# A change to a kernel

A Trainium2 kernel in raw Bass. Each change is traced through the code before it is run; then its result is given, and at the end why.

## The inputs

From the reference program:

~~~python
kernel_name = 'mk_prb_d1_jaxref_r4_92fa31'
~~~

The reference program's inputs, by name, type and shape:

~~~text
L0_attn_x: float32 [2, 1024, 512]
L0_attn_Wq: float32 [512, 512]
L0_attn_Wk: float32 [512, 512]
L0_attn_Wv: float32 [512, 512]
L0_attn_Wo: float32 [512, 512]
L0_ffn_router_weight: float32 [8, 512]
L0_ffn_e_score_correction_bias: float32 [8]
L0_ffn_gate_w: float32 [8, 352, 512]
L0_ffn_up_w: float32 [8, 352, 512]
L0_ffn_down_w: float32 [8, 512, 352]
L0_ffn_shared_gate_w: float32 [704, 512]
L0_ffn_shared_up_w: float32 [704, 512]
L0_ffn_shared_down_w: float32 [512, 704]
~~~

## The kernel

This version passes the check below. Parts that the changes do not touch are left out, as marked.

~~~python
import concourse.bass as bass
from concourse import mybir
from contextlib import ExitStack
F32 = mybir.dt.float32
F32R = mybir.dt.float32r
BF16 = mybir.dt.bfloat16
I32 = mybir.dt.int32
ALU = mybir.AluOpType
ACT = mybir.ActivationFunctionType
AX = mybir.AxisListType
B, S, D = 2, 1024, 512
T = B * S
H, DK = 16, 32
P = 128
NT = T // P
KC = D // P
TBW = 512
NTB = T // TBW
E, F = 8, 352
NSH = 2
NST = (2 * T + E * (P - 1)) // P
NSLOT = NST * P
FCH = [(0, 128), (128, 128), (256, 96)]
# ... lines 24 to 27 left out
def wait(eng, sem, value):
    if not (isinstance(value, int) and value <= 0):
        eng.wait_ge(sem, value)
def pipeline(eng, count, unroll, stages, back=0):
    deepest = max(lag for lag, _ in stages)
    first = max(1, -(-(deepest + back) // unroll))
    last = count // unroll
    def step(i, c):
        for lag, stage in stages:
            turn, at = divmod(c - lag, unroll)
            if isinstance(i, int):
                if 0 <= unroll * (i + turn) + at < count:
                    stage(i + turn, at)
            else:
                stage(i + turn, at)
    for i in range(min(first, last)):
        for c in range(unroll):
            step(i, c)
    if last > first:
        with eng.Fori(first, last) as i:
            for c in range(unroll):
                step(i, c)
    for c in range(count - unroll * last + deepest):
        step(last + c // unroll, c % unroll)
def moe_attention_kernel(nc, x, wqk, wv, wo, router, bias, gate, up, down, sgate, sup, sdown, out):
    qk_hi = nc.dram_tensor("qk_hi", [2 * D, T], F32, kind="Internal").ap()
    qk_lo = nc.dram_tensor("qk_lo", [2 * D, T], F32, kind="Internal").ap()
    v_dram = nc.dram_tensor("v_rows", [P, NT, H, 2 * DK], F32, kind="Internal").ap()
    row_dram = nc.dram_tensor("max_rows", [2 * H, S], F32, kind="Internal").ap()
    xn_dram = nc.dram_tensor("xn_rows", [T + P, D], F32, kind="Internal").ap()
    slots_dram = nc.dram_tensor("slots", [NSLOT, 2], F32, kind="Internal").ap()
    with ExitStack() as ctx:
        ident = ctx.enter_context(nc.sbuf_tensor("ident", [P, P], F32))
        slot_of = ctx.enter_context(nc.sbuf_tensor("slot_of", [P, NT, 2], I32))
        entry = ctx.enter_context(nc.sbuf_tensor("entry", [P, NT, 2, 2], F32))
        slot_table = ctx.enter_context(nc.sbuf_tensor("slot_table", [P, NST, 2], F32))
        expert_of = ctx.enter_context(nc.sbuf_tensor("expert_of", [P, NST], I32))
        with nc.sbuf_tensor("xt_hi", [P, KC, T], F32R) as xt_hi, \
                nc.sbuf_tensor("xt_lo", [P, KC, T], F32R) as xt_lo:
            norm_phase(nc, x, wv, xt_hi, xt_lo, ident, v_dram, xn_dram, out)
# ... lines 68 to 78 stand in the diff
            attend_phase(nc, ident, qk_hi, qk_lo, v_dram, row_dram, gate, up, g_sb, u_sb, attended)
            with nc.sbuf_tensor("d_sb", [P, E * len(FCH), D], F32) as d_sb:
                out_phase(nc, wo, down, ident, attended, d_sb, out)
                routed_phase(nc, ident, g_sb, u_sb, d_sb, slot_table, expert_of, xn_dram, attended,
                             out)
def allocator(nc, ctx):
    def sbuf(name, shape, dt=F32):
        return ctx.enter_context(nc.sbuf_tensor(name, shape, dt))
    def psum(name, shape):
        return ctx.enter_context(nc.psum_tensor(name, shape, F32))
# ... lines 89 to 94 stand in the diff
        U = 4
        x_tile = sbuf("x_tile", [P, U, D])
        stats = sbuf("stats", [P, U, 6])
        moments = sbuf("moments", [P, U, 2])
# ... lines 99 to 101 left out
        xn = sbuf("xn", [P, U, D])
        zeros = sbuf("zeros", [P, D])
        tile_hi = sbuf("tile_hi", [P, U, KC, P], F32R)
        tile_lo = sbuf("tile_lo", [P, U, KC, P], F32R)
        wv_raw = sbuf("wv_raw", [P, KC, D])
        wv_hi = sbuf("wv_hi", [P, KC, D], F32R)
        wv_lo = sbuf("wv_lo", [P, KC, D], F32R)
        v_stage = sbuf("v_stage", [P, U, H, 2 * DK], F32R)
        ps_t = [psum(f"ps_t{n}", [P, KC, P]) for n in range(U)]
        ps_v = [psum(f"ps_v{n}", [P, D]) for n in range(U)]
        x_loaded = [sem(f"x_loaded{n}") for n in range(U)]
# ... lines 113 to 134 left out
        zeros_ready = sem("zeros_ready")
        zeros_stored = sem("zeros_stored")
        with nc.Block() as block:
            @block.sync
            def _(sp):
                def load(i, c):
                    t = U * i + c
                    if isinstance(i, int) and i == 0 and c == U - 1:
                        sp.dma_start(wv_raw[:, :, :], wv).then_inc(wv_loaded, 16)
                    wait(sp, xn_ready, t - U + 1)
                    sp.dma_start(x_tile[:, c, :], x[bass.ds(t * P, P), :]).then_inc(x_loaded[c], 16)
                def store_xn(i, c):
                    t = U * i + c
                    wait(sp, xn_ready, t + 1)
                    sp.dma_start(xn_dram[bass.ds(t * P, P), :], xn[:, c, :]).then_inc(xn_stored[c], 16)
                def store_v(i, c):
                    t = U * i + c
# ... lines 152 to 161 stand in the diff
                    sp.wait_ge(v_stored[n], 16 * (NT // U))
            @block.gpsimd
            def _(pool):
                nc.gpsimd.memset(ident[:, :], 0.0).then_inc(ident_zeroed, 1)
# ... lines 166 to 170 left out
            def _(dve):
                def normalize(i, c):
                    t = U * i + c
                    wait(dve, x_loaded[c], 16 * (i + 1))
# ... lines 175 to 179 left out
                    nc.vector.tensor_scalar(var_eps[:, c:c + 1], moments[:, c, 1:2], EPS, None,
                                            ALU.add).then_inc(var_ready, 1)
                def scale(i, c):
# ... lines 183 to 188 left out
                    nc.vector.tensor_scalar(xn[:, c, :], x_tile[:, c, :], moments[:, c, 0:1],
                                            rstd[:, c:c + 1], ALU.subtract,
                                            ALU.mult).then_inc(xn_ready, 1)
                def lo(i, c):
# ... lines 193 to 196 left out
                    nc.vector.tensor_tensor(tile_lo[:, c], ps_t[c][:, :, :], tile_hi[:, c].bitcast(F32),
                                            ALU.subtract).then_inc(lo_ready, 1)
                def save_lo(i, c):
                    t = U * i + c
                    wait(dve, lo_ready, t + 1)
                    nc.vector.tensor_copy(xt_lo[:, :, bass.ds(t * P, P)], tile_lo[:, c]
                                          ).then_inc(lo_saved, 1)
                def v_lo(i, c):
# ... lines 205 to 207 left out
                    nc.vector.tensor_tensor(v[:, :, DK:], ps_v[c][:, :].rearrange("p (h d) -> p h d", h=H),
                                            v[:, :, 0:DK].bitcast(F32),
                                            ALU.subtract).then_inc(v_lo_ready, 1)
                nc.vector.memset(zeros[:, :], 0.0).then_inc(zeros_ready, 1)
                def split_wv(i, c):
                    if isinstance(i, int) and i == 0 and c == 0:
                        dve.wait_ge(wv_hi_ready, 1)
                        nc.vector.tensor_tensor(wv_lo[:, :, :], wv_raw[:, :, :],
                                                wv_hi[:, :, :].bitcast(F32),
                                                ALU.subtract).then_inc(wv_lo_ready, 1)
                pipeline(dve, NT, U, [(0, normalize), (0, scale), (1, lo), (1, split_wv), (1, save_lo),
                                      (3, v_lo)])
            @block.scalar
            def _(act):
                def split_wv(i, c):
                    if isinstance(i, int) and i == 0 and c == 0:
                        act.wait_ge(wv_loaded, 16)
                        nc.scalar.activation(wv_hi[:, :, :], wv_raw[:, :, :],
                                             ACT.Copy).then_inc(wv_hi_ready, 1)
# ... lines 227 to 231 left out
                def hi(i, c):
# ... lines 233 to 236 left out
                    nc.scalar.activation(tile_hi[:, c], ps_t[c][:, :, :], ACT.Copy).then_inc(hi_ready, 1)
                def save_hi(i, c):
                    t = U * i + c
                    wait(act, hi_ready, t + 1)
                    nc.scalar.activation(xt_hi[:, :, bass.ds(t * P, P)], tile_hi[:, c],
                                         ACT.Copy).then_inc(hi_saved, 1)
                def v_hi(i, c):
# ... lines 244 to 246 left out
                    nc.scalar.activation(v_stage[:, c, :, 0:DK],
                                         ps_v[c][:, :].rearrange("p (h d) -> p h d", h=H),
                                         ACT.Copy).then_inc(v_hi_ready, 1)
                pipeline(act, NT, U, [(0, root), (1, hi), (1, split_wv), (1, save_hi), (3, v_hi)])
            @block.tensor
            def _(pe):
# ... lines 253 to 271 left out
                    last.then_inc(v_done, 1)
                def first_multiply(i, c):
                    if isinstance(i, int) and i == 0 and c == 0:
                        pe.wait_ge(wv_lo_ready, 1)
# ... lines 276 to 282 stand in the diff
        CH = 2 * D // P
        w_raw = sbuf("w_raw", [P, U, KC, P])
        w_hi = sbuf("w_hi", [P, U, KC, P], F32R)
        w_lo = sbuf("w_lo", [P, U, KC, P], F32R)
        stage_hi = sbuf("stage_hi", [P, U, T], F32R)
        stage_lo = sbuf("stage_lo", [P, U, T], F32R)
# ... lines 289 to 295 stand in the diff
        G = E // 2
        group = sbuf("group", [P, NT, G])
        beats = sbuf("beats", [P, NT, E])
        rank = sbuf("rank", [P, NT, E])
# ... lines 300 to 304 left out
        ps_q = [psum(f"ps_q{n}", [P, TBW]) for n in range(NTB)]
# ... lines 306 to 310 left out
        stored = [sem(f"stored{n}") for n in range(U)]
# ... lines 312 to 319 left out
        w_hi_ready = sem("w_hi_ready")
        w_lo_ready = sem("w_lo_ready")
        q_done = sem("q_done")
        q_hi_ready = sem("q_hi_ready")
# ... lines 324 to 329 stand in the diff
        ranks_done = sem("ranks_done")
        with nc.Block() as block:
            @block.sync
            def _(sp):
                sp.dma_start(r_raw[:, :, :], router).then_inc(r_loaded, 16)
                sp.dma_start(bias_b[:, 0, :], bias.rearrange("(a e) -> a e", a=1).broadcast_to([P, E])).then_inc(bias_loaded, 16)
                def load(i, c):
                    t = U * i + c
                    wait(sp, w_lo_ready, t - U + 1)
                    sp.dma_start(w_raw[:, c], wqk[bass.ds(t, 1)].rearrange("a p k m -> (a p) k m")
                                 ).then_inc(w_loaded[c], 16)
                def store(i, c):
                    t = U * i + c
# ... lines 343 to 349 stand in the diff
            def _(act):
                act.wait_ge(r_loaded, 16)
                nc.scalar.activation(r_hi[:, :, :], r_raw[:, :, :], ACT.Copy).then_inc(r_hi_ready, 1)
                for n in range(NTB):
                    act.wait_ge(logits_done, n + 1)
                    nc.scalar.activation(logits_t[:, n * TBW:(n + 1) * TBW], ps_r[0:E, :],
                                         ACT.Copy).then_inc(logits_copied, 1)
                act.wait_ge(logits_turned, 1)
                nc.scalar.activation(score[:, :, :], ps_s[:, :, :], ACT.Sigmoid).then_inc(score_ready, 1)
                def split(i, c):
                    t = U * i + c
                    wait(act, w_loaded[c], 16 * (i + 1))
                    wait(act, q_done, NTB * (t - U + 1))
                    nc.scalar.activation(w_hi[:, c], w_raw[:, c], ACT.Copy).then_inc(w_hi_ready, 1)
                def evacuate(i, c):
                    t = U * i + c
                    wait(act, stored[c], 32 * i)
                    for n in range(NTB):
                        wait(act, q_done, NTB * t + n + 1)
                        nc.scalar.activation(stage_hi[:, c, n * TBW:(n + 1) * TBW], ps_q[n][:, :],
                                             ACT.Copy).then_inc(q_hi_ready, 1)
                pipeline(act, CH, U, [(0, split), (1, evacuate)])
            @block.tensor
            def _(pe):
                pe.wait_ge(r_lo_ready, 1)
                for n in range(NTB):
                    pe.wait_ge(logits_copied, n) if n else None
                    j = 0
                    for k in range(KC):
                        for a, b in ((r_hi, xt_hi), (r_lo, xt_hi), (r_hi, xt_lo)):
# ... lines 380 to 384 left out
                pe.wait_ge(logits_copied, NTB)
                for t in range(NT):
                    last = nc.tensor.transpose(ps_s[:, t, :], logits_t[:, t * P:(t + 1) * P],
                                               ident[0:E, 0:E])
                last.then_inc(logits_turned, 1)
                def multiply(i, c):
                    t = U * i + c
                    wait(pe, w_lo_ready, t + 1)
                    for n in range(NTB):
                        wait(pe, q_lo_ready, NTB * (t - 1) + n + 1)
                        j = 0
                        for k in range(KC):
                            for a, b in ((w_hi, xt_hi), (w_lo, xt_hi), (w_hi, xt_lo)):
# ... lines 398 to 402 left out
                pipeline(pe, CH, U, [(0, multiply)])
# ... lines 404 to 417 left out
            def _(pool):
# ... lines 419 to 428 left out
                def top2(value, n, flag):
                    then(nc.gpsimd.memset(rank[:, :, 0:n], 0.0))
                    for e in range(n):
                        then(nc.gpsimd.tensor_tensor(
                            lead[:, :, 0:n], value[:, :, e:e + 1].broadcast_to([P, NT, n]),
                            value[:, :, 0:n], ALU.subtract))
# ... lines 435 to 439 left out
                        then(nc.gpsimd.tensor_tensor(rank[:, :, 0:n], rank[:, :, 0:n],
                                                     beats[:, :, 0:n], ALU.add))
# ... lines 442 to 444 left out
                then(nc.gpsimd.tensor_tensor(biased[:, :, :], score[:, :, :],
                                             bias_b[:, :, :].broadcast_to([P, NT, E]), ALU.add))
                pairs = biased[:, :, :].rearrange("p t (g j) -> p t g j", j=2)
                then(nc.gpsimd.tensor_tensor(group[:, :, :], pairs[:, :, :, 0], pairs[:, :, :, 1],
                                             ALU.add))
                top2(group, G, group[:, :, :])
                for j in range(2):
                    then(nc.gpsimd.tensor_tensor(pairs[:, :, :, j], pairs[:, :, :, j],
# ... lines 453 to 458 stand in the diff
                nc.vector.tensor_tensor(r_lo[:, :, :], r_raw[:, :, :], r_hi[:, :, :].bitcast(F32),
                                        ALU.subtract).then_inc(r_lo_ready, 1)
                def split(i, c):
                    t = U * i + c
                    wait(dve, w_hi_ready, t + 1)
                    nc.vector.tensor_tensor(w_lo[:, c], w_raw[:, c], w_hi[:, c].bitcast(F32),
                                            ALU.subtract).then_inc(w_lo_ready, 1)
                def evacuate(i, c):
                    t = U * i + c
                    for n in range(NTB):
                        cols = slice(n * TBW, (n + 1) * TBW)
                        wait(dve, q_hi_ready, NTB * t + n + 1)
                        nc.vector.tensor_tensor(stage_lo[:, c, cols], ps_q[n][:, :],
                                                stage_hi[:, c, cols].bitcast(F32),
                                                ALU.subtract).then_inc(q_lo_ready, 1)
                pipeline(dve, CH, U, [(0, split), (1, evacuate)])
# ... lines 475 to 480 left out
                then(nc.vector.tensor_tensor(weight[:, :, :], chosen[:, :, :], score[:, :, :],
                                             ALU.mult))
                then(nc.vector.reduce_sum(total[:, :], weight[:, :, :], AX.X))
                then(nc.vector.tensor_scalar(total[:, :], total[:, :], 1e-20, None, ALU.add))
                then(nc.vector.reciprocal(total[:, :], total[:, :]))
                then(nc.vector.tensor_scalar(total[:, :], total[:, :], ROUTE_SCALE, None, ALU.mult))
                then(nc.vector.tensor_tensor(
                    weight[:, :, :], weight[:, :, :],
                    total[:, :].rearrange("p (t a) -> p t a", a=1).broadcast_to([P, NT, E]), ALU.mult))
                dve.wait_ge(ranks_done, 1)
                then(nc.vector.tensor_copy(earlier_of[:, :, :], ps_rank[:, :, :]))
                then(nc.vector.tensor_copy(count_of[:, :, :], ps_count[:, :, :]))
def attend_phase(nc, ident, q_hi, q_lo, v_dram, row_dram, gate, up, g_sb, u_sb, attended):
    HS = 4
    NB = 12
    U = HS * NB
# ... lines 497 to 516 left out
    assert all(BLOCKS[n][1] == 0 for n in STARTS) and ENDS[1] == NB - 1
    ROWS_BEFORE = {n: (n + TURN - ROW - ROW_LATER) // NB + 1 for n in ENDS}
    TURNS_BEFORE = sum((ROW - n - TURN - 1 + ROW_LATER) // NB + 1 for n in ENDS)
    DIAGONAL = [n for n, (qb, kt) in enumerate(BLOCKS) if kt >= 4 * qb]
# ... lines 521 to 526 left out
    with ExitStack() as ctx:
        sbuf, psum, sem = allocator(nc, ctx)
# ... lines 529 to 581 left out
        with nc.Block() as block:
            @block.sync
            def _(sp):
                def load_head(i, c):
# ... lines 586 to 588 left out
                    for n, (q_src, k_src) in enumerate(((q_hi, q_hi), (q_hi, q_lo), (q_lo, q_hi))):
                        rows = slice(n * DK, (n + 1) * DK)
# ... lines 591 to 609 left out
            def _(pool):
# ... lines 611 to 619 left out
                def lo(i, c):
# ... lines 621 to 625 left out
                    nc.gpsimd.tensor_tensor(prob_lo[:, c % NP, 0:w], prob[:, c % NP, 0:w],
                                            prob_hi[:, c % NP, 0:w].bitcast(F32),
                                            ALU.subtract).then_inc(lo_pool, 1)
                pipeline(pool, STEPS, U, [(0, lo)])
            @block.scalar
            def _(act):
# ... lines 632 to 643 left out
                def load_row(i, c):
# ... lines 645 to 648 left out
                    act.dma_start(qs[ROWS:ROWS + 1, c // NB, :].bitcast(F32),
                                  row_dram[bass.ds(g, 1), :]).then_inc(row_loaded[c // NB], 16)
# ... lines 651 to 658 left out
                def hi(i, c):
# ... lines 660 to 665 left out
                    nc.scalar.activation(prob_hi[:, c % NP, 0:w], prob[:, c % NP, 0:w],
                                         ACT.Copy).then_inc(hi_act, 1)
                def copy_o(i, c):
# ... lines 669 to 675 left out
                    nc.scalar.activation(o_copy[:, half, :], ps_o[half][0:VW, :],
                                         ACT.Copy).then_inc(o_copied, 1)
# ... lines 678 to 680 left out
            def _(dve):
# ... lines 682 to 697 left out
                def lo(i, c):
# ... lines 699 to 703 left out
                    nc.vector.tensor_tensor(prob_lo[:, c % NP, 0:w], prob[:, c % NP, 0:w],
                                            prob_hi[:, c % NP, 0:w].bitcast(F32),
                                            ALU.subtract).then_inc(lo_dve, 1)
                def hi(i, c):
# ... lines 708 to 715 left out
                def normalize(i, c):
# ... lines 717 to 727 left out
                    nc.vector.tensor_tensor(o_sum[:, :, :], ps_ot[:, :, 0:DK], o_part[:, :, :],
                                            ALU.add).then_inc(sum_ready, 1)
# ... lines 730 to 737 left out
                pipeline(dve, STEPS, U, [(LO, lo), (HI, hi), (NORM, normalize), (0, maximum)])
            @block.tensor
            def _(pe):
# ... lines 741 to 800 left out
                def turn_o(i, c):
# ... lines 802 to 808 left out
                    rows = HS * i + c // NB + ROWS_BEFORE[n]
                    wait(pe, row_ready, min(rows, B * H) if isinstance(rows, int) else rows)
# ... lines 811 to 814 left out
                pipeline(pe, STEPS, U, [(AHEAD, score), (0, maximum), (VALUE, value), (TURN, turn_o),
                                        (ROW, turn_row)])
def out_phase(nc, wo, down, ident, attended, d_sb, out):
    with ExitStack() as ctx:
# ... lines 819 to 825 stand in the diff
        a_tile = work[:, U:2 * U, :]
        y_tile = sbuf("y_tile", [P, U, D])
        a_hi = sbuf("a_hi", [P, U, KC, P], F32R)
        a_lo = sbuf("a_lo", [P, U, KC, P], F32R)
        ps_t = [psum(f"ps_at{n}", [P, KC, P]) for n in range(U)]
# ... lines 831 to 837 stand in the diff
        tile_ready = sem("a_tile_ready")
        turned = sem("a_turned")
        hi_ready = sem("a_hi_ready")
        lo_ready = sem("a_lo_ready")
        y_done = sem("a_y_done")
        added = sem("a_added")
# ... lines 844 to 858 stand in the diff
                    sp.dma_start(x_tile[:, c, :], out[bass.ds(t * P, P), :]).then_inc(x_loaded[c], 16)
                def store(i, c):
# ... lines 861 to 880 stand in the diff
                    t = U * i + c
                    wait(dve, turned, t - U + 1)
                    nc.vector.tensor_copy(a_tile[:, c, :], attended[:, bass.ds(t, 1), :]
                                          .rearrange("p a d -> p (a d)")).then_inc(tile_ready, 1)
                def lo(i, c):
                    t = U * i + c
                    wait(dve, hi_ready, t + 1)
                    nc.vector.tensor_tensor(a_lo[:, c], ps_t[c][:, :, :], a_hi[:, c].bitcast(F32),
                                            ALU.subtract).then_inc(lo_ready, 1)
                def add(i, c):
                    t = U * i + c
                    wait(dve, y_done, t + 1)
                    wait(dve, x_loaded[c], 16 * (i + 1))
# ... lines 894 to 904 stand in the diff
                    t = U * i + c
                    wait(pe, tile_ready, t + 1)
                    wait(pe, lo_ready, t - U + 1)
# ... lines 908 to 911 left out
                def multiply(i, c):
                    t = U * i + c
                    wait(pe, lo_ready, t + 1)
# ... lines 915 to 943 stand in the diff
        hid_lo = sbuf("hid_lo", [P, NF, TBW], F32R)
        tile_int = sbuf("tile_int", [P, NST], I32)
        tile_no = sbuf("tile_no", [P, NST, 1])
# ... lines 947 to 954 left out
        before = sbuf("before", [P, NT, E])
# ... lines 956 to 958 left out
        ps_y = [psum(f"ps_y{n}", [P, D]) for n in range(4)]
        placing = sem("placing")
        table_padded = sem("table_padded")
        loaded = sem("ffn_loaded")
        w_hi_ready = sem("ffn_w_hi")
        w_lo_ready = sem("ffn_w_lo")
# ... lines 965 to 970 left out
        y_done = sem("y_done")
        added = sem("added")
        stored = sem("out_stored")
        x_loaded = sem("acc_loaded")
# ... lines 975 to 1003 stand in the diff
                steps = [0]
                def then(instruction):
                    steps[0] += 1
                    instruction.then_inc(placing, 1)
                    pool.wait_ge(placing, steps[0])
                def fold(of, n, into):
                    while n > 2:
                        n //= 2
                        then(nc.gpsimd.tensor_tensor(of[:, :, 0:n], of[:, :, 0:n], of[:, :, n:2 * n],
                                                     ALU.add))
                    then(nc.gpsimd.tensor_tensor(into, of[:, :, 0:1], of[:, :, 1:2], ALU.add))
                then(nc.gpsimd.iota(pads[:, :], pattern=[[0, 1]], base=T, channel_multiplier=1))
                then(nc.gpsimd.memset(slot_table[:, :, 1], 0.0))
                nc.gpsimd.tensor_copy(slot_table[:, :, 0].bitcast(I32),
# ... lines 1018 to 1024 left out
                then(nc.gpsimd.tensor_tensor(
                    over[:, :, :], count_of[:, :, :].rearrange("p a e -> p e a")
                    .broadcast_to([P, E, NT]),
                    first_slot[:, :].rearrange("p (a t) -> p a t", a=1).broadcast_to([P, E, NT]),
                    ALU.subtract))
# ... lines 1030 to 1032 left out
                for e in range(1, E):
                    then(nc.gpsimd.tensor_tensor(first_tile[:, :, e:e + 1],
                                                 first_tile[:, :, e - 1:e], over[:, e - 1:e, 0:1],
                                                 ALU.add))
                then(nc.gpsimd.tensor_tensor(started[:, :, :], tile_no[:, :, :]
                                             .broadcast_to([P, NST, E]),
                                             first_tile[:, :, :].broadcast_to([P, NST, E]),
                                             ALU.subtract))
# ... lines 1041 to 1043 left out
                then(nc.gpsimd.tensor_scalar(started[:, :, 0:1], started[:, :, 0:1], -1.0, None,
                                             ALU.add))
                then(nc.gpsimd.tensor_copy(expert_of[:, :], started[:, :, 0]))
                then(nc.gpsimd.tensor_scalar(first_tile[:, :, :], first_tile[:, :, :], float(P),
                                             None, ALU.mult))
                then(nc.gpsimd.tensor_tensor(slot[:, :, :], earlier_of[:, :, :],
                                             first_tile[:, :, :].broadcast_to([P, NT, E]), ALU.add))
                then(nc.gpsimd.memset(before[:, :, 0:1], 0.0))
                for e in range(1, E):
                    then(nc.gpsimd.tensor_tensor(before[:, :, e:e + 1], before[:, :, e - 1:e],
                                                 chosen[:, :, e - 1:e], ALU.add))
                then(nc.gpsimd.tensor_tensor(before[:, :, :], before[:, :, :], chosen[:, :, :],
                                             ALU.mult))
                for n in (1, 0):
                    for of, into in ((weight, entry[:, :, n, 1:2]), (slot, slot_ab[:, :, n:n + 1])):
# ... lines 1059 to 1061 left out
                    if n:
                        then(nc.gpsimd.tensor_tensor(before[:, :, :], chosen[:, :, :],
                                                     before[:, :, :], ALU.subtract))
                    then(nc.gpsimd.tensor_copy(entry[:, :, n, 0].bitcast(I32), tokens[:, :]))
                then(nc.gpsimd.tensor_copy(slot_of[:, :, :], slot_ab[:, :, :]))
                pool.wait_ge(pads_stored, 16)
                n = 0
                for t in range(NT):
                    for k in range(2):
                        nc.gpsimd.indirect_dma_start(
                            slots_dram, bass.IndirectOffsetOnAxis(slot_of[:, t, k:k + 1], 0),
                            entry[:, t, k, :], None).then_inc(entries_stored, 16)
                        n += 16
                pool.wait_ge(entries_stored, n)
# ... lines 1076 to 1093 stand in the diff
                    for k, (f0, w) in enumerate(FCH):
                        n = NF * (NTB * e + tb) + k
                        wait(act, g_done, n + 1)
                        wait(act, hid_ready, n - 1)
                        s = (NF * tb + k) % 2
                        nc.scalar.activation(silu[0:w, s, :], ps_g[s][0:w, :], ACT.Silu).then_inc(silu_ready, 1)
                        wait(act, hid_ready, n + 1)
                        wait(act, y_done, 4 * (NTB * e + tb))
                        nc.scalar.activation(hid_hi[0:w, k, :], hid[0:w, 0, :], ACT.Copy).then_inc(hid_hi_ready, 1)
# ... lines 1103 to 1115 stand in the diff
                        t = 4 * tb + q
                        wait(dve, y_done, NT * e + t + 1)
                        wait(dve, added, NT * (e - 1) + t + 1)
                        nc.vector.tensor_tensor(acc[:, t, :], ps_y[q][:, :], acc[:, t, :],
                                                ALU.add).then_inc(added, 1)
                def block_e(i, c):
                    e = U * i + c
                    for tb in range(NTB):
                        for k, (f0, w) in enumerate(FCH):
                            n = NF * (NTB * e + tb) + k
                            s = (NF * tb + k) % 2
                            wait(dve, silu_ready, n + 1)
                            wait(dve, u_done, n + 1)
                            wait(dve, hid_lo_ready, n)
                            nc.vector.tensor_tensor(hid[0:w, 0, :], ps_u[s][0:w, :], silu[0:w, s, :],
                                                    ALU.mult).then_inc(hid_ready, 1)
                            wait(dve, hid_hi_ready, n + 1)
# ... lines 1133 to 1146 stand in the diff
                            n = NF * (NTB * e + tb) + k
                            s = (NF * tb + k) % 2
                            for ps, hi, lo, done, read in ((ps_g, g_hi, g_lo, g_done, silu_ready),
                                                           (ps_u, u_hi, u_lo, u_done, hid_ready)):
                                wait(pe, read, n - 1)
                                j = 0
                                for kc in range(KC):
                                    for a, b in ((hi, xt_hi), (lo, xt_hi), (hi, xt_lo)):
# ... lines 1155 to 1159 left out
                        for chunks in (range(NF - 1), (NF - 1,)):
                            wait(pe, hid_lo_ready, NF * (NTB * e + tb) + chunks[-1] + 1)
                            for q in range(4):
                                wait(pe, added, NT * e + 4 * tb + q - 3)
                                for k in chunks:
                                    w = FCH[k][1]
                                    for a, b in ((hid_hi, d_hi), (hid_hi, d_lo), (hid_lo, d_hi)):
                                        last = nc.tensor.matmul(
                                            ps_y[q][:, :], a[0:w, k, q * P:(q + 1) * P],
                                            b[0:w, c, k, :], start=(k == 0 and a is hid_hi and b is d_hi),
                                            stop=(k == NF - 1 and a is hid_lo))
                                if k == NF - 1:
                                    last.then_inc(y_done, 1)
                pipeline(pe, NSH, U, [(0, block_e)])
def routed_phase(nc, ident, g_sb, u_sb, d_sb, slot_table, expert_of, xn_dram, work, out):
    with ExitStack() as ctx:
        sbuf, psum, sem = allocator(nc, ctx)
        U = 8
        R = 4
        NF = len(FCH)
        rows = sbuf("rows", [P, U], I32)
        xg = work[:, 0:R, :]
        y = work[:, R:2 * R, :]
        xg_t = work[:, 2 * R:3 * R, :].rearrange("p u (k t) -> p u k t", k=KC)
        silu = sbuf("silu_r", [P, R, F])
        hid = sbuf("hid_r", [P, R, F])
        hid_t = sbuf("hid_t", [P, R, NF, P])
# ... lines 1187 to 1189 left out
        ps_h = psum("ps_ht", [P, NF, P])
        ps_y = [psum(f"ps_ry{n}", [P, D]) for n in range(2)]
# ... lines 1192 to 1200 left out
        y_done = sem("ry_done")
# ... lines 1202 to 1204 left out
        with nc.Block() as block:
            @block.gpsimd
            def _(pool):
                def gather(i, c):
# ... lines 1209 to 1212 left out
                    nc.gpsimd.indirect_dma_start(
                        xg[:, c % R, :], None, xn_dram,
                        bass.IndirectOffsetOnAxis(rows[:, c:c + 1], 0)).then_inc(gathered[c % R], 16)
                def scatter(i, c):
# ... lines 1217 to 1220 left out
                    nc.gpsimd.indirect_dma_start(
                        out, bass.IndirectOffsetOnAxis(rows[:, c:c + 1], 0), y[:, c % R, :], None,
                        compute_op=ALU.add).then_inc(scattered, 16)
                pipeline(pool, NST, U, [(0, gather), (3, scatter)])
                pool.wait_ge(scattered, 16 * NST)
            @block.scalar
            def _(act):
                def turn_x(i, c):
# ... lines 1229 to 1231 left out
                    nc.scalar.activation(xg_t[:, c % R], ps_t[:, :, :], ACT.Copy).then_inc(x_ready, 1)
# ... lines 1233 to 1240 left out
            def _(dve):
# ... lines 1242 to 1253 left out
                def turn_h(i, c):
                    j = U * i + c
                    wait(dve, h_turned, j + 1)
                    wait(dve, y_done, j - R + 1)
# ... lines 1258 to 1260 left out
                def weigh(i, c):
                    j = U * i + c
                    wait(dve, y_done, j + 1)
# ... lines 1264 to 1269 left out
            def _(pe):
# ... lines 1271 to 1299 left out
                def down(i, c):
# ... lines 1301 to 1309 left out
                    last.then_inc(y_done, 1)
                pipeline(pe, NST, U, [(2, turn_h), (0, turn_x), (1, gate_up), (2, down)], back=R)
def kernel(L0_attn_x, L0_attn_Wq, L0_attn_Wk, L0_attn_Wv, L0_attn_Wo, L0_ffn_router_weight,
# ... lines 1313 to 1325 left out
    a = {k: np.asarray(v) for k, v in dict(
# ... lines 1327 to 1329 left out
        sd=L0_ffn_shared_down_w).items()}
# ... lines 1331 to 1352 left out
~~~

## The check

Each version is built for the chip and then run in the instruction-level simulator with its race detector on. The run must end, and the outputs must be finite and agree with the reference within bounds. A version can fail by a data race, a semaphore race, a deadlock, NaN or inf, wrong values, a read of memory that it has not written, or a refusal by the build. The simulator fills memory that was never written with NaN and refuses most reads of bytes that still belong to an earlier tile. The race detector takes semaphore waits and drains, with what follows from them, as order. Queue order serves between TensorE's matmuls and transposes, except in the row-tile case below; on another engine it does not order a compute instruction's write after an earlier compute instruction's read, whatever the distance. It also counts as data races, when nothing orders them, two engines on one PSUM bank and 32-partition quadrant, reads included; two matmuls from different row tiles of one tiling mode into one bank and quadrant; and two Pool instructions in which different Q7 cores both read or both write the same 16 partitions, the cores being counted from each operand's start partition. A wait on an engine's compute instruction covers its earlier compute instructions. Most reads of SBUF or PSUM bytes last written under another tensor's name are refused, padding included.

## Change 1, to the kernel above

~~~diff
--- before.py
+++ after.py
@@ -68,11 +68,20 @@
             with nc.sbuf_tensor("chosen", [P, NT, E], F32) as chosen, \
                     nc.sbuf_tensor("weight", [P, NT, E], F32) as weight, \
                     nc.sbuf_tensor("earlier_of", [P, NT, E], F32) as earlier_of, \
-                    nc.sbuf_tensor("count_of", [P, 1, E], F32) as count_of:
+                    nc.sbuf_tensor("count_of", [P, 1, E], F32) as count_of, \
+                    ExitStack() as weights_ctx:
+                shared_w = []
+                for name, chunks, width in (("sg", KC, F), ("su", KC, F), ("sd", len(FCH), D)):
+                    shared_w.append(tuple(
+                        weights_ctx.enter_context(nc.sbuf_tensor(name + part, shape, dt))
+                        for part, shape, dt in (("_raw", [P, chunks, width], F32),
+                                                ("_hi", [P, NSH, chunks, width], F32R),
+                                                ("_lo", [P, NSH, chunks, width], F32R))))
                 project_phase(nc, wqk, router, bias, xt_hi, xt_lo, ident, chosen, weight,
-                              earlier_of, count_of, qk_hi, qk_lo)
-                shared_phase(nc, x, sgate, sup, sdown, xt_hi, xt_lo, chosen, weight, earlier_of,
-                             count_of, slot_of, entry, slot_table, expert_of, slots_dram, out)
+                              earlier_of, count_of, shared_w, sgate, sup, sdown, qk_hi, qk_lo)
+                shared_phase(nc, x, sgate, sup, sdown, shared_w, xt_hi, xt_lo, chosen, weight,
+                             earlier_of, count_of, slot_of, entry, slot_table, expert_of,
+                             slots_dram, out)
         g_sb = ctx.enter_context(nc.sbuf_tensor("g_sb", [P, E * KC, F], F32))
         u_sb = ctx.enter_context(nc.sbuf_tensor("u_sb", [P, E * KC, F], F32))
         with nc.sbuf_tensor("attended", [P, NT, D], F32) as attended:
@@ -89,6 +98,20 @@
     def sem(name):
         return ctx.enter_context(nc.semaphore(name))
     return sbuf, psum, sem
+def load_shared_block(sp, e, shared_w, gate, up, down, loaded):
+    for (raw, _, _), src in zip(shared_w, (gate, up)):
+        sp.dma_start(raw[:, :, :], src[e]).then_inc(loaded, 16)
+    raw = shared_w[2][0]
+    sp.dma_start(raw[:, 0:2, :], down[e, 0:2 * P, :].rearrange("(k p) d -> p k d", p=P)
+                 ).then_inc(loaded, 16)
+    sp.dma_start(raw[0:FCH[-1][1], 2, :], down[e, 2 * P:F, :]).then_inc(loaded, 16)
+def shared_parts(shared_w, e):
+    for raw, hi, lo in shared_w[:2]:
+        yield raw[:, :, :], hi[:, e], lo[:, e]
+    raw, hi, lo = shared_w[2]
+    w = FCH[-1][1]
+    yield raw[:, 0:2, :], hi[:, e, 0:2], lo[:, e, 0:2]
+    yield raw[0:w, 2, :], hi[0:w, e, 2], lo[0:w, e, 2]
 def norm_phase(nc, x, wv, xt_hi, xt_lo, ident, v_dram, xn_dram, out):
     with ExitStack() as ctx:
         sbuf, psum, sem = allocator(nc, ctx)
@@ -152,10 +175,12 @@
                     wait(sp, v_lo_ready, t + 1)
                     sp.dma_start(v_dram[:, bass.ds(t, 1)].rearrange("p a h d -> p (a h) d"),
                                  v_stage[:, c].bitcast(F32)).then_inc(v_stored[c], 16)
-                pipeline(sp, NT, U, [(0, load), (3, store_xn), (5, store_v)])
-                sp.wait_ge(zeros_ready, 1)
-                sp.dma_start(xn_dram[T:, :], zeros[:, :]).then_inc(zeros_stored, 16)
-                sp.dma_start(out[T:, :], zeros[:, :]).then_inc(zeros_stored, 16)
+                def store_zeros(i, c):
+                    if isinstance(i, int) and i == 1 and c == 0:
+                        sp.wait_ge(zeros_ready, 1)
+                        sp.dma_start(xn_dram[T:, :], zeros[:, :]).then_inc(zeros_stored, 16)
+                        sp.dma_start(out[T:, :], zeros[:, :]).then_inc(zeros_stored, 16)
+                pipeline(sp, NT, U, [(0, load), (0, store_zeros), (3, store_xn), (5, store_v)])
                 sp.wait_ge(zeros_stored, 32)
                 for n in range(U):
                     sp.wait_ge(xn_stored[n], 16 * (NT // U))
@@ -276,7 +301,7 @@
                     multiply(i, c)
                 pipeline(pe, NT, U, [(0, transpose), (1, first_multiply)])
 def project_phase(nc, wqk, router, bias, xt_hi, xt_lo, ident, chosen, weight, earlier_of, count_of,
-                  qk_hi, qk_lo):
+                  shared_w, sgate, sup, sdown, qk_hi, qk_lo):
     with ExitStack() as ctx:
         sbuf, psum, sem = allocator(nc, ctx)
         U = 2
@@ -289,7 +314,7 @@
         r_raw = sbuf("r_raw", [P, KC, E])
         r_hi = sbuf("r_hi", [P, KC, E], F32R)
         r_lo = sbuf("r_lo", [P, KC, E], F32R)
-        logits_t = sbuf("logits_t", [E, T])
+        logits_t = stage_lo[0:E, U - 1, :].bitcast(F32)
         bias_b = sbuf("bias_b", [P, 1, E])
         score = sbuf("score", [P, NT, E])
         biased = sbuf("biased", [P, NT, E])
@@ -324,6 +349,9 @@
         q_lo_ready = sem("q_lo_ready")
         routing = sem("routing")
         weighing = sem("weighing")
+        shared_loaded = sem("shared_loaded")
+        shared_hi_ready = sem("shared_hi_ready")
+        shared_lo_ready = sem("shared_lo_ready")
         ones_ready = sem("ones_ready")
         earlier_ready = sem("earlier_ready")
         chosen_ready = sem("chosen_ready")
@@ -343,7 +371,10 @@
                     wait(sp, q_lo_ready, NTB * (t + 1))
                     sp.dma_start(qk_hi[bass.ds(t * P, P), :], stage_hi[:, c].bitcast(F32)).then_inc(stored[c], 16)
                     sp.dma_start(qk_lo[bass.ds(t * P, P), :], stage_lo[:, c].bitcast(F32)).then_inc(stored[c], 16)
-                pipeline(sp, CH, U, [(0, load), (2, store)])
+                def load_shared(i, c):
+                    if isinstance(i, int) and i == 0 and c == U - 1:
+                        load_shared_block(sp, 0, shared_w, sgate, sup, sdown, shared_loaded)
+                pipeline(sp, CH, U, [(0, load), (0, load_shared), (2, store)])
                 for n in range(U):
                     sp.wait_ge(stored[n], 32 * (CH // U))
             @block.scalar
@@ -453,6 +484,12 @@
                                                  group[:, :, :], ALU.mult))
                 top2(biased, E, chosen[:, :, :])
                 nc.gpsimd.tensor_copy(chosen_bf[:, :, :], chosen[:, :, :]).then_inc(chosen_ready, 1)
+                pool.wait_ge(shared_loaded, 64)
+                for n, (raw, hi, lo) in enumerate(shared_parts(shared_w, 0)):
+                    nc.gpsimd.tensor_copy(hi, raw).then_inc(shared_hi_ready, 1)
+                    pool.wait_ge(shared_hi_ready, n + 1)
+                    nc.gpsimd.tensor_tensor(lo, raw, hi.bitcast(F32),
+                                            ALU.subtract).then_inc(shared_lo_ready, 1)
             @block.vector
             def _(dve):
                 dve.wait_ge(r_hi_ready, 1)
@@ -819,7 +856,7 @@
         sbuf, psum, sem = allocator(nc, ctx)
         U = 2
         work = sbuf("work", [P, 2 * U, D])
-        wo_raw = work
+        wo_raw = d_sb[:, E * len(FCH) - KC:, :]
         wo_hi = sbuf("wo_hi", [P, KC, D], F32R)
         wo_lo = sbuf("wo_lo", [P, KC, D], F32R)
         x_tile = work[:, 0:U, :]
@@ -831,7 +868,7 @@
         ps_y = [psum(f"ps_ay{n}", [P, D]) for n in range(U)]
         x_loaded = [sem(f"xr_loaded{n}") for n in range(U)]
         y_stored = [sem(f"y_stored{n}") for n in range(U)]
-        wo_loaded = sem("wo_loaded")
+        wo_loaded = [sem(f"wo_loaded{k}") for k in range(KC)]
         down_loaded = sem("down_loaded")
         wo_hi_ready = sem("wo_hi_ready")
         wo_lo_ready = sem("wo_lo_ready")
@@ -844,15 +881,15 @@
         with nc.Block() as block:
             @block.sync
             def _(sp):
-                sp.dma_start(wo_raw[:, :, :], wo).then_inc(wo_loaded, 16)
+                for k in range(KC):
+                    sp.dma_start(wo_raw[:, k, :], wo[:, k, :]).then_inc(wo_loaded[k], 16)
                 TAIL = FCH[-1][1]
-                for e in range(E):
+                def load_down(e):
                     at = len(FCH) * e
                     sp.dma_start(d_sb[:, at:at + 2, :], down[e, 0:2 * P, :]
                                  .rearrange("(k p) d -> p k d", p=P)).then_inc(down_loaded, 16)
                     sp.dma_start(d_sb[0:TAIL, at + 2, :], down[e, 2 * P:F, :]
                                  ).then_inc(down_loaded, 16)
-                sp.wait_ge(wo_lo_ready, 1)
                 def load(i, c):
                     t = U * i + c
                     wait(sp, added, t - U + 1)
@@ -861,20 +898,31 @@
                     t = U * i + c
                     wait(sp, added, t + 1)
                     sp.dma_start(out[bass.ds(t * P, P), :], y_tile[:, c, :]).then_inc(y_stored[c], 16)
-                pipeline(sp, NT, U, [(0, load), (3, store)])
+                def load_downs(i, c):
+                    if isinstance(i, int) and i <= 1:
+                        e = U * i + c
+                        if e == 3:
+                            sp.wait_ge(wo_lo_ready, KC)
+                        load_down(2 * e)
+                        load_down(2 * e + 1)
+                pipeline(sp, NT, U, [(0, load), (0, load_downs), (3, store)])
                 sp.wait_ge(down_loaded, 32 * E)
                 for n in range(U):
                     sp.wait_ge(y_stored[n], 16 * (NT // U))
             @block.scalar
             def _(act):
-                act.wait_ge(wo_loaded, 16)
-                nc.scalar.activation(wo_hi[:, :, :], wo_raw[:, :, :], ACT.Copy).then_inc(wo_hi_ready, 1)
                 def hi(i, c):
                     t = U * i + c
                     wait(act, turned, t + 1)
                     wait(act, y_done, t - U + 1)
                     nc.scalar.activation(a_hi[:, c], ps_t[c][:, :, :], ACT.Copy).then_inc(hi_ready, 1)
-                pipeline(act, NT, U, [(0, hi)])
+                def split_wo(i, c):
+                    if isinstance(i, int) and i == 0 and c == 0:
+                        for k in range(KC):
+                            act.wait_ge(wo_loaded[k], 16)
+                            nc.scalar.activation(wo_hi[:, k, :], wo_raw[:, k, :],
+                                                 ACT.Copy).then_inc(wo_hi_ready, 1)
+                pipeline(act, NT, U, [(0, hi), (0, split_wo)])
             @block.vector
             def _(dve):
                 def copy(i, c):
@@ -894,11 +942,14 @@
                     wait(dve, y_stored[c], 16 * i)
                     nc.vector.tensor_tensor(y_tile[:, c, :], ps_y[c][:, :], x_tile[:, c, :],
                                             ALU.add).then_inc(added, 1)
-                dve.wait_ge(wo_hi_ready, 1)
-                nc.vector.tensor_tensor(wo_lo[:, :, :], wo_raw[:, :, :], wo_hi[:, :, :].bitcast(F32),
-                                        ALU.subtract).then_inc(wo_lo_ready, 1)
-                dve.wait_ge(wo_lo_ready, 1)
-                pipeline(dve, NT, U, [(0, copy), (1, lo), (2, add)])
+                def split_wo(i, c):
+                    if isinstance(i, int) and i == 0 and c == 0:
+                        for k in range(KC):
+                            dve.wait_ge(wo_hi_ready, k + 1)
+                            nc.vector.tensor_tensor(wo_lo[:, k, :], wo_raw[:, k, :],
+                                                    wo_hi[:, k, :].bitcast(F32),
+                                                    ALU.subtract).then_inc(wo_lo_ready, 1)
+                pipeline(dve, NT, U, [(0, copy), (1, lo), (1, split_wo), (2, add)])
             @block.tensor
             def _(pe):
                 def turn(i, c):
@@ -915,29 +966,22 @@
                     wait(pe, added, t - U + 1)
                     n = 0
                     for k in range(KC):
+                        if isinstance(i, int) and i == 0 and c == 0:
+                            pe.wait_ge(wo_lo_ready, k + 1)
                         for a, b in ((a_hi, wo_hi), (a_hi, wo_lo), (a_lo, wo_hi)):
                             last = nc.tensor.matmul(ps_y[c][:, :], a[:, c, k, :], b[:, k, :],
                                                     start=(n == 0), stop=(n == 3 * KC - 1))
                             n += 1
                     last.then_inc(y_done, 1)
-                pe.wait_ge(wo_lo_ready, 1)
                 pipeline(pe, NT, U, [(0, turn), (1, multiply)])
-def shared_phase(nc, x, gate, up, down, xt_hi, xt_lo, chosen, weight, earlier_of, count_of,
-                 slot_of, entry, slot_table, expert_of, slots_dram, out):
+def shared_phase(nc, x, gate, up, down, shared_w, xt_hi, xt_lo, chosen, weight, earlier_of,
+                 count_of, slot_of, entry, slot_table, expert_of, slots_dram, out):
     with ExitStack() as ctx:
         sbuf, psum, sem = allocator(nc, ctx)
         U = 2
         NF = len(FCH)
         acc = sbuf("acc", [P, NT, D])
-        g_raw = sbuf("g_raw", [P, KC, F])
-        u_raw = sbuf("u_raw", [P, KC, F])
-        d_raw = sbuf("d_raw", [P, NF, D])
-        g_hi = sbuf("g_hi", [P, U, KC, F], F32R)
-        g_lo = sbuf("g_lo", [P, U, KC, F], F32R)
-        u_hi = sbuf("u_hi", [P, U, KC, F], F32R)
-        u_lo = sbuf("u_lo", [P, U, KC, F], F32R)
-        d_hi = sbuf("d_hi", [P, U, NF, D], F32R)
-        d_lo = sbuf("d_lo", [P, U, NF, D], F32R)
+        (_, g_hi, g_lo), (_, u_hi, u_lo), (_, d_hi, d_lo) = shared_w
         silu = sbuf("silu", [P, 2, TBW])
         hid = sbuf("hid", [P, 1, TBW])
         hid_hi = sbuf("hid_hi", [P, NF, TBW], F32R)
@@ -975,29 +1019,19 @@
         pads_stored = sem("pads_stored")
         entries_stored = sem("entries_stored")
         table_loaded = sem("table_loaded")
-        WEIGHTS = ((g_raw, g_hi, g_lo), (u_raw, u_hi, u_lo), (d_raw, d_hi, d_lo))
-        TAIL = FCH[-1][1]
+        assert NSH == 2
         with nc.Block() as block:
             @block.sync
             def _(sp):
-                def load(i, c):
-                    e = U * i + c
-                    wait(sp, w_lo_ready, 4 * e)
-                    for raw, src in ((g_raw, gate), (u_raw, up)):
-                        sp.dma_start(raw[:, :, :], src[bass.ds(e, 1)].rearrange("a p k f -> (a p) k f")
-                                     ).then_inc(loaded, 16)
-                    rows = down[bass.ds(e, 1)].rearrange("a f d -> (a f) d")
-                    sp.dma_start(d_raw[:, 0:2, :], rows[0:2 * P, :].rearrange("(k p) d -> p k d", p=P)
-                                 ).then_inc(loaded, 16)
-                    sp.dma_start(d_raw[0:TAIL, 2, :], rows[2 * P:F, :]).then_inc(loaded, 16)
+                load_shared_block(sp, 1, shared_w, gate, up, down, loaded)
                 sp.dma_start(acc[:, :, :], x.rearrange("(t p) d -> p t d", p=P)).then_inc(x_loaded, 16)
-                pipeline(sp, NSH, U, [(0, load)])
                 sp.wait_ge(table_padded, 1)
                 sp.dma_start(slots_dram.rearrange("(j p) a -> p j a", p=P), slot_table[:, :, :]
                              ).then_inc(pads_stored, 16)
-                sp.wait_ge(added, NSH * NT)
-                for t in range(NT):
-                    sp.dma_start(out[t * P:(t + 1) * P, :], acc[:, t, :]).then_inc(stored, 16)
+                for tb in range(NTB):
+                    sp.wait_ge(added, (NSH - 1) * NT + 4 * (tb + 1))
+                    for t in range(4 * tb, 4 * (tb + 1)):
+                        sp.dma_start(out[t * P:(t + 1) * P, :], acc[:, t, :]).then_inc(stored, 16)
                 sp.wait_ge(stored, 16 * NT)
             @block.gpsimd
             def _(pool):
@@ -1076,18 +1110,11 @@
                 pool.dma_start(slot_table[:, :, :], slots_dram.rearrange("(j p) a -> p j a", p=P)
                                ).then_inc(table_loaded, 16)
                 pool.wait_ge(table_loaded, 16)
-            def weight_parts(c):
-                for raw, hi, lo in WEIGHTS[:2]:
-                    yield raw[:, :, :], hi[:, c], lo[:, c]
-                yield d_raw[:, 0:2, :], d_hi[:, c, 0:2], d_lo[:, c, 0:2]
-                yield d_raw[0:TAIL, 2, :], d_hi[0:TAIL, c, 2], d_lo[0:TAIL, c, 2]
             @block.scalar
             def _(act):
-                def split(i, c):
-                    e = U * i + c
-                    wait(act, loaded, 64 * (e + 1))
-                    wait(act, y_done, NT * (e - U + 1))
-                    for raw, hi, lo in weight_parts(c):
+                def split_next():
+                    act.wait_ge(loaded, 64)
+                    for raw, hi, lo in shared_parts(shared_w, 1):
                         nc.scalar.activation(hi, raw, ACT.Copy).then_inc(w_hi_ready, 1)
                 def chunks(i, c, tb):
                     e = U * i + c
@@ -1103,13 +1130,14 @@
                 def block_e(i, c):
                     for tb in range(NTB):
                         chunks(i, c, tb)
-                pipeline(act, NSH, U, [(0, split), (1, block_e)])
+                        if c == 0 and tb == 0:
+                            split_next()
+                pipeline(act, NSH, U, [(0, block_e)])
             @block.vector
             def _(dve):
-                def split(i, c):
-                    e = U * i + c
-                    for n, (raw, hi, lo) in enumerate(weight_parts(c)):
-                        wait(dve, w_hi_ready, 4 * e + n + 1)
+                def split_next():
+                    for n, (raw, hi, lo) in enumerate(shared_parts(shared_w, 1)):
+                        dve.wait_ge(w_hi_ready, n + 1)
                         nc.vector.tensor_tensor(lo, raw, hi.bitcast(F32), ALU.subtract).then_inc(w_lo_ready, 1)
                 def add(e, i, c, tb):
                     for q in range(4):
@@ -1133,14 +1161,17 @@
                             nc.vector.tensor_tensor(hid_lo[0:w, k, :], hid[0:w, 0, :],
                                                     hid_hi[0:w, k, :].bitcast(F32),
                                                     ALU.subtract).then_inc(hid_lo_ready, 1)
+                        if c == 0 and tb == 0:
+                            dve.wait_ge(x_loaded, 16)
                         add(e, i, c, tb)
-                dve.wait_ge(x_loaded, 16)
-                pipeline(dve, NSH, U, [(0, split), (1, block_e)])
+                        if c == 0 and tb == 0:
+                            split_next()
+                pipeline(dve, NSH, U, [(0, block_e)])
             @block.tensor
             def _(pe):
                 def block_e(i, c):
                     e = U * i + c
-                    wait(pe, w_lo_ready, 4 * (e + 1))
+                    wait(pe, w_lo_ready, 4 * e)
                     for tb in range(NTB):
                         toks = slice(tb * TBW, (tb + 1) * TBW)
                         for k, (f0, w) in enumerate(FCH):
~~~

### Trace

**Step 1. The diff in order.**
- Top level: nine tensors `sg/su/sd` + `_raw/_hi/_lo` now live across project and shared phases.
- Helpers: `load_shared_block` (4 DMAs, +64) and `shared_parts` (4 parts).
- norm: the two zero stores move into an SP stage at i=1, c=0.
- project: `logits_t` becomes a view of `stage_lo[0:E, 1, :]`. SP loads block 0, Pool splits it. Three semaphores are added.
- out: `wo_raw` becomes `d_sb[:, 20:24, :]`, with `wo_loaded` per k and the split in four pieces. Down loads are spread over SP trips, and the DVE, PE and SP prologue waits go.
- shared: weights come from `shared_w`, only block 1 is loaded and split (after tb=0), PE waits `4 * e`, the `x_loaded` wait moves, and stores go per tb.

**Step 2. Space in the project phase.** Bytes per partition:
- Outer tensors: ident 512, slot_of 128, entry 256, slot_table 312, expert_of 156, together 1364. xt_hi and xt_lo take 65536. chosen, weight, earlier_of and count_of take 1568.
- New: sg 5632+11264+11264 = 28160, su the same, sd 6144+12288+12288 = 30720, together 87040.
- Phase: w_* 12288, stage_* 32768, r_* 384, bias_b 32, score, biased, beats and rank 2048, group 256.

The sum is 203284. The Trainium skill's SBUF page gives about 208 KiB usable, so about 9,500 remain. Lines 300 to 304 are left out; names used elsewhere (`lead`, `chosen_bf`, `total`) are at most 512 each. In the shared phase the same nine shapes only changed owner.

**Step 3. norm `store_zeros`.** U=4, deepest 5, so first = ceil(5/4) = 2 and last = 4. The trips i=0 and 1 are Python ints, so (1,0) is emitted once; the tail starts at i=4. The `zeros` memset precedes the DVE pipeline and `sp.wait_ge(zeros_ready, 1)` stands before the stores. `zeros_stored` 32 is still awaited. Rows T: are disjoint from the `xn` rows.

**Step 4. `logits_t` on `stage_lo`.** Could DVE overwrite the logits before PE transposes them?
- ACT writes the view, then PE transposes after `logits_copied` 4, and its last transpose raises `logits_turned`.
- ACT passes `act.wait_ge(logits_turned, 1)` before any `evacuate`, hence before any `q_hi_ready`.
- DVE writes `stage_lo[:, 1, cols]` at t=1 only after `wait(dve, q_hi_ready, 4 + n + 1)`.

The chain PE, ACT, DVE closes the write after read. SP's store of slot 1 waits `q_lo_ready` 8, after the full rewrite. The tensor name is one for both uses, and the bitcast keeps 4 bytes and start partition 0.

**Step 5. Block 0 load and split.** SP: U=2, deepest 2, first 1; (0,1) emits the block after `load(0,1)`, whose wait value is 0. The four DMAs total 64, and Pool waits the full 64.

Pool part n copies raw to hi, waits `shared_hi_ready` n+1, then subtracts into lo. That wait covers the copy. The parts touch disjoint bytes; part 3 is rows 0:96 on both read and write. All operands start at partition 0, so each Q7 core stays on its own 16 partitions, and none is in PSUM. The F32R output of a Pool `tensor_copy` is new in the printed lines; Pool `tensor_tensor` already writes F32R `prob_lo`. Rounding on Pool copies is something the Trainium skill does not say. Were hi unrounded, lo would be zero and precision would suffer, but an output converted to its dtype gives the intended split.

Nobody waits on `shared_lo_ready`. Does PE read block 0 too early in the next phase? The reads are in a later `nc.Block()`. The printed lines show no explicit wait, so the order rests on the end of the Block. The same boundary stands between the last `save_lo` of `xt_lo` in norm and project, but there PE's `pe.wait_ge(r_lo_ready, 1)`, on a later DVE compute instruction, covers that write as well. This remains the risk.

**Step 6. shared SP.** `load_shared_block(sp, 1, ...)` overwrites raw, last read by Pool in the previous Block. The phase-local `loaded` reaches 64. Stores: `added` counts 16 for e=0, then 4 per tb. For tb=0 the wait is 20, which means t=0..3 of e=1; for tb=3 it is 32. These are final values, and later adds touch other t.

**Step 7. shared ACT, DVE, PE.** `pipeline(…, NSH=2, U=2, [(0, block_e)])` has first 1, last 1 and no tail, giving (0,0) and (0,1), both ints.
- PE e=0: value 0 is skipped, so it starts at once.
- ACT: three chunks at tb=0, then `loaded` 64 and four splits into hi[:, 1].
- DVE: three chunks, `x_loaded` 16, four adds, then splits on `w_hi_ready` 1..4.
- PE e=1: waits 4, which is the four `w_lo_ready` increments.

A cycle? ACT's split waits only on DMA. DVE's adds at tb=0 need y_done 1..4, which need `hid_lo_ready` 3, already produced. ACT tb=1 needs `hid_ready` from DVE tb=1, after DVE's split, whose inputs ACT issued earlier. No cycle. The dropped `y_done` wait had values of 0 or below here, which `wait` skips; slot 1 has no earlier reader in this phase. The first acc read follows `x_loaded`.

**Step 8. out: `wo_raw` inside `d_sb`.** Slots 20..23. Expert e occupies 3e..3e+2: e=5 ends at 17, e=6 is 18..20, e=7 is 21..23. SP: deepest 3, U=2, first 2, so i=0,1 are ints and the stage's e runs 0..3, loading experts 0-1, 2-3, 4-5, 6-7. Before 6-7, `sp.wait_ge(wo_lo_ready, KC)`: DVE's fourth subtraction waited `wo_hi_ready` 4, so ACT's reads are covered as well. All eight are loaded, 256 = 32*E.

**Step 9. out: removed prologues.** The old waits on `wo_lo_ready` on SP and DVE shielded `work`, where wo_raw lay. `work` now holds only x_tile and a_tile, so early loads and copies are free.
- ACT (0,0): `hi` t=0, then four splits, each on its own `wo_loaded[k]`.
- DVE (0,1): copy 1, lo 0, split_wo. first = 1, so it is emitted once with an int i.
- PE (0,1): turn 1, multiply 0 with `wo_lo_ready` k+1; later multiplies follow it on PE. wo_hi is covered through DVE's wait.

For a hang: `hi(0)` needs turn 0, which needs copy 0. SP (1,0) waits `added` 1, which needs multiply 0, whose wo DMAs were issued first. SP (1,1) waits `added` 2, which needs t=1 from loads already issued. Nothing waits backwards.

**Step 10. Weighing.** No fault follows from the printed lines. The riskiest new access is PE's unwaited read of block 0's `lo` parts across the Block boundary, with the Pool copy to F32R next. The riskiest alias, `wo_raw` on `d_sb`, is closed by `sp.wait_ge(wo_lo_ready, KC)`, and the logits alias by `act.wait_ge(logits_turned, 1)`. The forecast is a pass; if it fails, a race at the Block boundary is the likelier way.

Verdict before the run: it passes the check (chance of passing: 87 in 100).

### Result

The version passed the check.

## Why change 1 passed

A near version deadlocked:

~~~text
DeadlockException: Deadlock detected!
simulate(): machine quiescent with 5 timeline(s) still parked — deadlock:
  The program has branches, so an instruction said to be still to come may never run.
  Core 0: SP is stuck at I-6820 (EventSemaphore, just after kernel.py:900): down_loaded (Sem223) is 192 and must be >= 256. Everything found on this core that adds to it has run; SP I-6750 (DMACopy, kernel.py:891) is the last in program order.
[cut]
~~~

From that version to this one:

~~~diff
--- before.py
+++ after.py
@@ -902,9 +902,9 @@
                     if isinstance(i, int) and i <= 1:
                         e = U * i + c
-                        if e == 0:
+                        if e == 3:
                             sp.wait_ge(wo_lo_ready, KC)
                         load_down(2 * e)
                         load_down(2 * e + 1)
-                pipeline(sp, NT, U, [(0, load), (1, load_downs), (3, store)])
+                pipeline(sp, NT, U, [(0, load), (0, load_downs), (3, store)])
                 sp.wait_ge(down_loaded, 32 * E)
                 for n in range(U):
~~~

The fragile place is SP's `load_downs`, which emits code only where `isinstance(i, int) and i <= 1`. In `pipeline`, deepest lag 3 and U=2 give `first` 2, so i is an int only in trips 0 and 1, until the tail at 8. With `(0, load_downs)` the stage gets e = 0, 1, 2, 3 there: all eight experts, 8 * 32 = 256 on `down_loaded`.

The near version had `(1, load_downs)`. Its first step asks for index -1 and is skipped, then come e = 0, 1, 2. The call for e = 3 falls in the `Fori` body, where i is no int, and nothing is emitted. Six experts add 192, while SP waits for `32 * E`. The message says exactly this: 192, must be >= 256, everything that adds has run. The other parked timelines likely wait for SP at the Block's end. The rule comes from the code of `pipeline` and the guard.

The other changed line, `e == 3` for `e == 0`, did not cause the hang. Experts 6 and 7, whose slots 18..23 cover `wo_raw` in 20..23, still have to be loaded after its last reader. `sp.wait_ge(wo_lo_ready, KC)` does that.

On a chip. No chip run of this version is shown, and a pass in the simulator leaves that open.

The trace in hindsight. The forecast was right. Step 8 decided it: it ran SP's trips, found e = 0..3 at ints, and matched 256 with `32 * E`, the count the near version misses. Step 2 rested on left-out allocations for its margin of about 9,500 bytes; the build found room. Step 5 left two doubts open: PE's read of block 0 across the Block boundary, and the Pool copy into F32R. The pass settles both for the simulator only. Step 6's overwrite of raw rests on the same boundary.

To carry over. When a run-once action guarded by `isinstance(i, int)` is moved into a software pipeline, count for its lag which calls fall in the unrolled trips, and compare the increments emitted with the final wait. Where its loads overwrite an aliased buffer, check that the wait on that buffer's last reader precedes the first overlapping load.
